# A change to a kernel

A Trainium2 kernel in raw Bass. Each change is traced through the code before it is run; then its result is given, and at the end why.

## The inputs

From the reference program:

~~~python
kernel_name = 'mk_conv_seq_d4_conv_nhwc768_r2_fec910'
~~~

The reference program's inputs, by name, type and shape:

~~~text
x: float32 [2, 64, 64, 384]
L0_conv_w1: float32 [2, 8, 48, 48]
L0_conv_b1: float32 [2, 8, 48]
L0_conv_w2: float32 [2, 8, 48, 48]
L0_conv_b2: float32 [2, 8, 48]
L1_conv_w1: float32 [2, 8, 48, 48]
L1_conv_b1: float32 [2, 8, 48]
L1_conv_w2: float32 [2, 8, 48, 48]
L1_conv_b2: float32 [2, 8, 48]
L2_conv_w1: float32 [8, 48, 48, 2]
L2_conv_b1: float32 [8, 48, 2]
L2_conv_w2: float32 [8, 48, 48, 2]
L2_conv_b2: float32 [8, 48, 2]
L3_conv_w1: float32 [2, 8, 48, 48]
L3_conv_b1: float32 [2, 8, 48]
L3_conv_w2: float32 [2, 8, 48, 48]
L3_conv_b2: float32 [2, 8, 48]
~~~

## The kernel

This version passes the check below. Parts that the changes do not touch are left out, as marked.

~~~python
import numpy as np
B, H, W, C = 2, 64, 64, 384
NB = 8
BS = C // NB
P = 128
NT = C // P
HP = H // 2
KW = W // 2 + 1
Q = 64
TOK = H * W
BANK = 512
BANKS = 8
ONE = BS
HALF = 64
MROWS = HALF + BS
LAMBDA = 0.01
S1_GROUP = 3
S1_UNITS = -(-HP // S1_GROUP)
# ... lines 19 to 29 stand in the diff
PREP_OPERANDS, PREP_STEPS = 6, 10
TAIL = 5 * INV_UNITS
def group(n, size, total):
    return n * size, min(size, total - n * size)
def forward_order():
    s1 = [[("S1", t, g) for g in range(S1_UNITS)] for t in range(NT)]
# ... lines 36 to 47 stand in the diff
        if n < STEPS:
            mid += [("S2", n, u) for u in range(s2_units(n))]
        for lag, s in ((1, "S3"), (2, "S4")):
            if 0 <= n - lag < STEPS:
                mid += [(s, n - lag, 0), (s, n - lag, 1)]
    return forward_order() + mid + inverse_order()
def hartley_order():
    def cols(m):
# ... lines 56 to 73 left out
        self.order = order
        self.unit, self.by, self.emptied = {}, {}, {}
        self.vec = self.act = 0
        for n, key in enumerate(order):
# ... lines 78 to 104 left out
    rows = np.array([2 * hp + j for j in range(2) for hp in range(HP)])
# ... lines 106 to 138 left out
    parts = {"identity": np.eye(P), "dft_w": dft_w, "dft_h": dft_h, "dft_h_uv": dft_h_uv, "inv_h": inv_h,
             "inv_h_dht": inv_h_dht, "inv_w": inv_w, "inv_w_dht": inv_w_dht}
    parts = {n: a.reshape(P, -1).astype(np.float32) for n, a in parts.items()}
    return parts, fwd_c.reshape(P, -1).astype(np.float32), inv_c.reshape(P, -1).astype(np.float32)
def build(nc, x, consts, fwd_c_dram, inv_c_dram, conv_w3, conv_w4, conv_bias, l1_w3, l1_w3_bias, l1_q, l1_e, l1_t,
# ... lines 144 to 152 left out
    with ctx:
        def sb(name, shape):
            return ctx.enter_context(nc.sbuf_tensor(name, shape, F32))
        def sem(name):
            return ctx.enter_context(nc.semaphore(name))
# ... lines 158 to 161 left out
        second_in = dram("second_in", (TOK, C))
        l1_first = dram("l1_first", (MROWS, NB * MROWS))
        l1_second = dram("l1_second", (MROWS, NB * HALF))
        X = sb("X", [P, NT, HP, P])
        mid = sb("mid", [P, NB * HALF * KW])
        D = sb("D", [P, KW, C])
        ring = sb("ring", [P, 2 * P * KW])
# ... lines 169 to 171 left out
        Bm = mid[:, 0:KW * C].rearrange("p (k c) -> p k c", c=C)
        tables = mid[:, KW * C:KW * C + (NT + NB // 2) * C]
        warm = sb("warm", [P, 2 + NT])
        def cst(name):
            at, n = const_at[name]
# ... lines 177 to 180 left out
        def E(t):
            at = (t % 2) * P * HP
# ... lines 183 to 185 left out
        def in_ring(sizes):
            at, views = 0, []
            for n in sizes:
                views.append(ring[:, at:at + n])
                at += n
            assert at <= 2 * P * KW
            return views
# ... lines 193 to 202 stand in the diff
        w3_l1 = w3_l1.rearrange("p (b r) -> p b r", r=MROWS)
        w4_l1 = w4_l1.rearrange("p (b r) -> p b r", r=HALF)
        fwd_c = tables[:, 0:NT * C].rearrange("p (t c) -> p t c", c=C)
        inv_c = tables[:, NT * C:].rearrange("p (g c) -> p g c", c=C)
        def tile_in_D(t):
            return Dflat[:, t * HP * P:(t + 1) * HP * P]
        def tile_in_X(t):
            return X[:, t].rearrange("p h c -> p (h c)")
        Dflat = D[:, :, :].rearrange("p k c -> p (k c)")
        Xflat = X[:, :, :, :].rearrange("p t h c -> p (t h c)")
        prep, at = {}, 0
        for name, n in (("v0", NB * MROWS), ("v1", NB * MROWS), ("v", NB * MROWS), ("q0", NB * MROWS), ("q1", NB * MROWS),
# ... lines 215 to 217 left out
            at += n
        bank = [ctx.enter_context(nc.psum_tensor(f"bank{i}", [P, BANK], F32)) for i in range(BANKS)]
        filled = sem("filled")
        vec_emptied = sem("vec_emptied")
        act_emptied = sem("act_emptied")
# ... lines 223 to 228 stand in the diff
        prep_product = sem("prep_product")
        prep_stored = sem("prep_stored")
        weights_loaded = sem("weights_loaded")
# ... lines 232 to 238 stand in the diff
        x_free = [sem(f"x_free{t}") for t in range(NT)]
        residual = sem("residual")
        residual_halved = sem("residual_halved")
        pads_zeroed = sem("pads_zeroed")
        pads_written = sem("pads_written")
        flipped_loaded = [sem(f"flipped_loaded{n}") for n in range(2)]
        flipped_placed = sem("flipped_placed")
# ... lines 246 to 251 stand in the diff
            def __init__(self, layer, plan, fills, vec, act, copies=None):
                self.copies = copies
                self.layer, self.plan = layer, plan
# ... lines 255 to 259 left out
            def bank(self, key):
                return bank[self.plan.unit[key] % BANKS]
            def fill_of(self, key):
                return self.fills + self.plan.unit[key] + 1
            def wait_filled(self, eng, key):
                eng.wait_ge(filled, self.fill_of(key))
            def wait_emptied(self, eng, *keys):
                for engine, emptied, before in (("vec", vec_emptied, self.vec), ("act", act_emptied, self.act)):
                    counts = [self.plan.emptied[key] for key in keys if self.plan.by[key] == engine]
                    if counts:
                        eng.wait_ge(emptied, before + max(counts))
# ... lines 271 to 279 stand in the diff
            return Pass(1, dht, i * dht.fills + 2 * conv.fills, i * dht.vec + 2 * conv.vec,
                        i * dht.act + 2 * conv.act, i * NT + (B + 1) * NT)
        def pass_l23(i, layer):
            n = layer - 2
# ... lines 284 to 289 left out
        def clips_before(i, layer):
# ... lines 291 to 294 left out
            return i * (2 * CLIPS) + (2 * PAIRS + layer * CLIPS)
        block = ctx.enter_context(nc.Block())
        @block.sync
        def _(sp):
# ... lines 299 to 307 stand in the diff
            for i in range(B):
                if i > 0:
                    sp.wait_ge(filled, pass_l0(i).fills - TAIL)
                for t in range(NT):
                    load(x[i], t)
# ... lines 313 to 325 stand in the diff
                if i > 0:
# ... lines 327 to 333 stand in the diff
                for m in range(PAIRS):
                    if m >= 2:
                        sp.wait_ge(flipped_placed, i * PAIRS + m - 1)
                    k0, nk = group(m, 2, KW)
                    for k in range(nk):
                        sp.dma_start(flipped[m % 2][k * H:(k + 1) * H], image[:, (W - k0 - k) % W]
# ... lines 340 to 353 stand in the diff
        @block.gpsimd
        def _(pool):
            pool.wait_ge(prep_v_loaded, 2 * 16)
            v0, v1, v = (prep[n].rearrange("p (b r) -> p b r", r=MROWS) for n in ("v0", "v1", "v"))
# ... lines 358 to 363 left out
            nc.gpsimd.tensor_scalar(prep["v"][0:MROWS], prep["v"][0:MROWS], 0.5, None,
                                    ALU.mult).then_inc(prep_v_step, 1)
            pool.wait_ge(prep_v_step, 5)
            pool.wait_ge(prep_step, PREP_STEPS)
            pool.dma_start(l1_first, prep["v"][0:MROWS]).then_inc(prep_stored, 16)
            pool.dma_start(l1_second, prep["w4"][0:MROWS]).then_inc(prep_stored, 16)
            pool.wait_ge(prep_stored, 32)
            pool.dma_start(l1_first[ONE:ONE + 1], l1_w3_bias).then_inc(prep_stored, 16)
# ... lines 372 to 390 stand in the diff
                    pool.wait_ge(filled, p.fills)
                nc.gpsimd.memset(Bpad[:, :, :, BS:], 0.0).then_inc(pads_zeroed, 1)
            pool.wait_ge(prep_stored, 48)
            free_tiles(0)
            for i in range(B):
                zero_pads(pass_l0(i))
                store(pass_l0(i), after_l0[i], i + 1)
            store_second(1, B + 1)
            for i in range(B):
                p = pass_l1(i)
                for m in range(PAIRS):
                    k0, nk = group(m, 2, KW)
                    columns = [sum(group(n, 2, KW)[1] for n in range(m % 2, end, 2)) for end in (m + 1, PAIRS)]
                    pool.wait_ge(flipped_loaded[m % 2], 16 * (i * columns[1] + columns[0]))
                    if m >= 2:
                        p.wait_filled(pool, ("TJ", m - 2, 1))
                    n = nk * H
                    nc.gpsimd.tensor_copy(
                        J[m % 2][0:n, :, HALF:MROWS].rearrange("p b (t c) -> p b t c", t=NT),
                        flipped[m % 2][0:n].rearrange("p (t b c) -> p b t c", t=NT, b=NB)).then_inc(flipped_placed, 1)
# ... lines 411 to 413 left out
            for i in range(B):
# ... lines 415 to 417 left out
                p.wait_filled(pool, ("S1", NT - 1, S1_UNITS - 1))
                nc.gpsimd.tensor_scalar(X[:, :, :, :].rearrange("p t h c -> p (t h c)"),
                                        X[:, :, :, :].rearrange("p t h c -> p (t h c)"), 0.5, None,
                                        ALU.mult).then_inc(residual_halved, 1)
                store(pass_l23(i, 3), out[i], B + 4 + i)
        @block.tensor
        def _(pe):
            def forward(p, x_ready):
# ... lines 426 to 436 stand in the diff
                            mm = nc.tensor.matmul(p.bank(key)[:, k * n:(k + 1) * n], lhsT, dft_w,
# ... lines 438 to 444 stand in the diff
                        k0, nk = group(g, T_GROUP, KW)
                        for k in range(nk):
                            mm = nc.tensor.transpose(p.bank(key)[:, k * P:(k + 1) * P], A(t)[:, :, k0 + k], identity)
                        mm.then_inc(filled, 1)
                s1(0)
                s1(1)
                t1(0)
                s1(2)
                t1(1)
# ... lines 454 to 465 stand in the diff
                            n = rhs.shape[1]
                            mm = nc.tensor.matmul(p.bank(key)[:, at:at + n], D[:, k, t * P:(t + 1) * P], rhs,
                                                  start=True, stop=True)
# ... lines 469 to 475 stand in the diff
                        for k in range(T_GROUP):
                            mm = nc.tensor.transpose(p.bank(key)[:, k * P:(k + 1) * P], E(t)[:, :, u * T_GROUP + k],
# ... lines 478 to 484 stand in the diff
                        nc.tensor.matmul(p.bank(key)[:, :], p.inv_w, G(t)[:, u * BANK:(u + 1) * BANK],
                                         start=True, stop=True).then_inc(filled, 1)
                s5(0)
                s5(1)
# ... lines 489 to 493 left out
                s6(1)
                s6(2)
            def mlp(p, i):
                def s2(n):
# ... lines 498 to 505 stand in the diff
                        mm.then_inc(filled, 1)
                def s3(n):
                    a, _, nk = step_of(n)
                    p.wait_emptied(pe, ("S2", n, s2_units(n) - 1))
# ... lines 510 to 515 left out
                def s4(n):
                    a, _, nk = step_of(n)
                    for b in range(2):
                        key = ("S4", n, b)
# ... lines 520 to 528 stand in the diff
                pe.wait_ge(pads_zeroed, passes + 1)
                for n in range(STEPS + 2):
                    if n < STEPS:
# ... lines 532 to 538 left out
            def hartley(p, i):
                def f2(m):
                    k0, nk = group(m, 2, KW)
                    pe.wait_ge(folded, i * PAIRS + (m + 1))
                    for k in range(nk):
                        key = ("F2", m, k)
                        p.wait_bank(pe, key)
                        for t in range(NT):
                            mm = nc.tensor.matmul(p.bank(key)[:, t * P:(t + 1) * P], Bm[:, k0 + k, t * P:(t + 1) * P],
                                                  dft_h_uv, start=True, stop=True)
                        mm.then_inc(filled, 1)
                def cf(m):
# ... lines 551 to 553 left out
                    for t in range(NT):
                        mm = nc.tensor.matmul(p.bank(key)[0:nk * H, 0:C], UV[:, t, 0:nk * H], fwd_c[:, t],
                                              start=t == 0, stop=t == NT - 1)
                    mm.then_inc(filled, 1)
                def tj(m):
                    p.wait_emptied(pe, ("CF", m))
                    pe.wait_ge(flipped_placed, i * PAIRS + (m + 1))
                    for half in range(2):
                        key = ("TJ", m, half)
                        p.wait_bank(pe, key)
                        for b in range(4):
                            mm = nc.tensor.transpose(p.bank(key)[0:MROWS, b * P:(b + 1) * P], J[m % 2][:, half * 4 + b],
                                                     identity)
                        mm.then_inc(filled, 1)
                def h1(m):
                    nk = group(m, 2, KW)[1]
                    for half in range(2):
                        key = ("H1", m, half)
                        p.wait_bank(pe, key)
                        p.wait_emptied(pe, ("TJ", m, half))
# ... lines 574 to 577 left out
                        mm.then_inc(filled, 1)
                def h2(m):
# ... lines 580 to 582 left out
                    for b in range(NB):
                        row, g = b % 2 * HALF, b // 2
                        mm = nc.tensor.matmul(p.bank(key)[row:row + HALF, g * P:g * P + nk * H], w4_l1[0:MROWS, b],
                                              hid[b // 4][0:MROWS, b % 4 * P:b % 4 * P + nk * H],
                                              start=True, stop=True)
                    mm.then_inc(filled, 1)
                def ci(m):
                    p.wait_emptied(pe, ("H2", m))
                    n = group(m, 2, KW)[1] * H
                    for part, cols in (("even", slice(0, EVEN)), ("odd", slice(EVEN, C))):
                        key = ("CI", m, part)
                        p.wait_bank(pe, key)
                        for g in range(NB // 2):
                            mm = nc.tensor.matmul(p.bank(key)[0:n, 0:cols.stop - cols.start],
                                                  shrunk[m % 2][:, g * P:g * P + n], inv_c[:, g, cols],
                                                  start=g == 0, stop=g == NB // 2 - 1)
                        mm.then_inc(filled, 1)
# ... lines 600 to 615 left out
                p.wait_emptied(pe, ("CI", PAIRS - 1, "even"))
                p.wait_emptied(pe, ("CI", PAIRS - 1, "odd"))
            pe.wait_ge(prep_step, PREP_OPERANDS)
            for b in range(NB):
                mm = nc.tensor.matmul(bank[BANKS - 1][0:MROWS, b * BS:(b + 1) * BS],
                                      prep["q"][0:BS, b * MROWS:(b + 1) * MROWS], prep["e"][0:BS, b * BS:(b + 1) * BS],
                                      start=True, stop=True)
            mm.then_inc(prep_product, 1)
            pe.wait_ge(consts_loaded, 16)
# ... lines 625 to 651 stand in the diff
                stage, t, g = key
                p.wait_filled(eng, key)
                if stage == "S1":
                    h0, nh = group(g, S1_GROUP, HP)
                    dst = A(t)[:, :, :].rearrange("p (a h) k -> p h a k", h=HP)[:, h0:h0 + nh]
                    src = p.bank(key)[:, 0:nh * 4 * KW].rearrange("p (h a k) -> p h a k", a=4, k=KW)
                else:
                    k0, nk = group(g, T_GROUP, KW)
                    if p.layer == 1:
                        dst = Bm[:, k0:k0 + nk, t * P:(t + 1) * P]
                        src = p.bank(key)[:, 0:nk * P].rearrange("p (k c) -> p k c", c=P)
                    else:
# ... lines 664 to 669 stand in the diff
                    continue
                stage, t, u = key
                p.wait_filled(eng, key)
                if stage == "S5":
                    dst = E(t).rearrange("p (j q) h -> p q j h", j=2)[:, 8 * u:8 * u + 8]
                    copy(dst, p.bank(key)[:, :].rearrange("p (q j h) -> p q j h", j=2, h=HP)).then_inc(emptied, 1)
                elif stage == "T2":
                    copy(G(t)[:, u * BANK:(u + 1) * BANK], p.bank(key)[:, :]).then_inc(emptied, 1)
                else:
                    rows4 = X[:, t, 4 * u:4 * u + 4].rearrange("p h c -> p (h c)")
                    nc.vector.scalar_tensor_tensor(out=rows4, in0=p.bank(key)[:, :], scalar=p.scale_out, in1=rows4,
                                                   op0=ALU.mult, op1=ALU.add).then_inc(emptied, 1)
        @block.scalar
        def _(act):
            def copy(dst, src):
                return nc.scalar.activation(dst, src, ACT.Copy)
            def mlp(p, i):
                for n in range(STEPS + 1):
                    if n < STEPS:
# ... lines 689 to 695 stand in the diff
                                    "p (k a h) -> p k a h", a=2, h=H)
                                for ri in range(2):
                                    lo = b * BANK + at * H
                                    dst = modes[n % 2][ri * HALF:(ri + 1) * HALF, lo:lo + cols * H]
                                    moved = nc.scalar.activation(dst.rearrange("p (k h) -> p k h", h=H),
                                                                 src[:, :, ri], ACT.Copy, scale=p.scale_in)
                            moved.then_inc(act_emptied, 1)
                    if n == 0:
                        act.wait_ge(weights_loaded, mlp_passes_before(i, p.layer) * 48 + 48)
                    if n > 0:
                        a, _, nk = step_of(n - 1)
# ... lines 707 to 712 left out
            def hartley(p, i):
                def f2(m):
                    for k in range(group(m, 2, KW)[1]):
                        key = ("F2", m, k)
                        p.wait_filled(act, key)
                        cols = slice(k * H, (k + 1) * H)
                        src = p.bank(key)[:, 0:NT * P].rearrange("p (t a n) -> p t a n", a=2, n=H)
                        copy(UV[HALF:P, 0, cols], src[HALF:P, 0, 1]).then_inc(v_placed, 1)
# ... lines 721 to 723 left out
                        act.wait_ge(v_placed, i * KW + (2 * m + k + 1))
                        copy(UV[HALF:MIDDLE, 0, cols], src[HALF:MIDDLE, 0, 0]).then_inc(act_emptied, 1)
                def ci(m):
                    key = ("CI", m, "even")
                    p.wait_filled(act, key)
                    k0, nk = group(m, 2, KW)
                    for k in range(nk):
                        src, dst = p.bank(key)[k * H:(k + 1) * H, 0:EVEN], D[0:H, k0 + k]
# ... lines 732 to 734 left out
                        last = copy(dst[:, C - 1:2 * P - 1:-1], src[:, MIDDLE:])
                    last.then_inc(act_emptied, 1)
                f2(0)
                for m in range(PAIRS):
                    n = group(m, 2, KW)[1] * H
                    for half in range(2):
                        key = ("TJ", m, half)
                        p.wait_filled(act, key)
                        copy(pair[half][0:MROWS].rearrange("p (b n) -> p b n", n=P)[:, :, 0:n],
                             p.bank(key)[0:MROWS].rearrange("p (b n) -> p b n", n=P)[:, :, 0:n]).then_inc(act_emptied, 1)
# ... lines 745 to 754 left out
                    if m > 0:
                        ci(m - 1)
# ... lines 757 to 765 stand in the diff
            nc.scalar.activation(warm[:, 1:2], warm[:, 0:1], ACT.Relu).then_inc(act_emptied, 1)
            with act.Fori(0, B) as i:
                p = pass_l0(i)
                empty_forward(p, act, "act", copy, act_emptied)
# ... lines 770 to 783 left out
        def _(vec):
            def copy(dst, src):
                return nc.vector.tensor_copy(dst, src)
            def clip_to(p, key, held, src, clips, done):
                p.wait_filled(vec, key)
                if done is not None:
                    vec.wait_ge(vec_emptied, p.vec + done)
                nc.vector.tensor_scalar(held, src, -LAMBDA, LAMBDA, ALU.max, ALU.min).then_inc(clipped, 1)
                vec.wait_ge(clipped, clips)
            def set_signs(p, i):
                vec.wait_ge(weights_loaded, mlp_passes_before(i, p.layer) * 48 + 48)
                for w, end in ((w3, P), (w4, MROWS)):
                    nc.vector.tensor_scalar(w[HALF:end, :, 0:BS], w[HALF:end, :, 0:BS], -1.0, None,
# ... lines 797 to 805 stand in the diff
                if copy_input is not None:
                    for t in range(NT):
                        copy_input(t)
                vec.wait_ge(residual, p.copies)
                clips = clips_before(i, p.layer)
# ... lines 811 to 829 stand in the diff
                p.wait_filled(vec, ("T1", NT - 1, T1_UNITS - 1))
                both = ring[:, NT * P:NT * P + 2 * NB * MROWS].rearrange("p (b r) -> p b r", r=MROWS)
                nc.vector.memset(both[:, :, ONE:ONE + 1], 1.0).then_inc(pads_written, 1)
                nc.vector.memset(both[:, :, ONE + 1:HALF], 0.0).then_inc(pads_written, 1)
                def cf(m):
                    key, n = ("CF", m), group(m, 2, KW)[1] * H
                    p.wait_filled(vec, key)
                    copy(J[m % 2][0:n, :, 0:BS],
                         p.bank(key)[0:n, 0:C].rearrange("p (b c) -> p b c", c=BS)).then_inc(vec_emptied, 1)
                def ci(m):
                    key = ("CI", m, "odd")
                    p.wait_filled(vec, key)
                    k0, nk = group(m, 2, KW)
                    for k in range(nk):
                        src, dst = p.bank(key)[k * H:(k + 1) * H, 0:C - EVEN], D[H:P, k0 + k]
                        copy(dst[:, MIDDLE:P], src[:, 0:P - MIDDLE])
                        copy(dst[:, 2 * P:], src[:, P - MIDDLE:])
                        nc.vector.tensor_scalar(dst[:, P - MIDDLE:0:-1], src[:, 0:P - MIDDLE], -1.0, None, ALU.mult)
                        last = nc.vector.tensor_scalar(dst[:, 2 * P - 1:P - 1:-1], src[:, P - MIDDLE:], -1.0, None,
                                                       ALU.mult)
                    last.then_inc(vec_emptied, 1)
                def fold(m):
                    k0, nk = group(m, 2, KW)
                    b = Bm[:, k0:k0 + nk]
                    ranges = ((b[:, :, 1:P - MIDDLE + 1], b[:, :, P - 1:MIDDLE - 1:-1]),
                              (b[:, :, P:2 * P], b[:, :, C - 1:2 * P - 1:-1]))
                    for low, high in ranges:
                        nc.vector.tensor_tensor(high, low, high, ALU.subtract).then_inc(subtracted, 1)
                    vec.wait_ge(subtracted, i * (2 * PAIRS) + (2 * m + 2))
                    for low, high in ranges:
# ... lines 860 to 866 stand in the diff
                for t in range(NT):
                    copy_input(t)
                vec.wait_ge(residual, p.copies)
                for c in (0, MIDDLE - 1):
                    nc.vector.memset(D[H:P, :, c:c + 1], 0.0)
                for m in range(PAIRS):
                    if m + 1 < PAIRS:
                        cf(m + 1)
                    if m + 2 < PAIRS:
                        fold(m + 2)
                    key, n = ("H2", m), group(m, 2, KW)[1] * H
                    src, held, dst = (v.rearrange("p (g n) -> p g n", n=P)[:, :, 0:n]
                                      for v in (p.bank(key)[:, :], clip_l1, shrunk[m % 2]))
                    clip_to(p, key, held, src, clips + (m + 1), p.plan.emptied[("H2", m - 1)] if m else None)
                    nc.vector.tensor_tensor(dst, src, held, ALU.subtract).then_inc(vec_emptied, 1)
                    if m > 0:
                        ci(m - 1)
                ci(PAIRS - 1)
# ... lines 885 to 894 stand in the diff
                                                   op0=ALU.mult, op1=ALU.add).then_inc(differed[t], 1)
            nc.vector.memset(warm[:, 0:1], 0.0).then_inc(vec_emptied, 1)
            steps = 0
            def step(ins):
                nonlocal steps
                steps += 1
                ins.then_inc(prep_step, 1)
            def after_steps():
# ... lines 903 to 909 stand in the diff
            step(nc.vector.tensor_tensor(prep["e"][0:BS], prep["e0"][0:BS], prep["e1"][0:BS], ALU.subtract))
            after_steps()
            step(nc.vector.tensor_scalar(q[0:BS, :, 0:BS], q[0:BS, :, 0:BS], 0.5, None, ALU.mult))
            step(nc.vector.tensor_scalar(q[0:BS, :, HALF:], q[0:BS, :, HALF:], 0.5, None, ALU.mult))
            step(nc.vector.scalar_tensor_tensor(out=prep["e"][0:BS], in0=prep["e"][0:BS], scalar=0.5,
# ... lines 915 to 920 stand in the diff
            step(nc.vector.tensor_scalar(t0[HALF:MROWS], t0[HALF:MROWS], 0.5, None, ALU.mult))
            after_steps()
# ... lines 923 to 928 left out
            with vec.Fori(0, B) as i:
                p = pass_l0(i)
                empty_forward(p, vec, "vec", copy, vec_emptied)
                mlp(p, i, lambda t: copy_residual(p, t, i + 1, i * 16 + 16, 0))
                empty_inverse(p, vec, "vec", copy, vec_emptied)
            mix(1, pass_l0(1))
            with vec.Fori(0, B) as i:
                p = pass_l1(i)
                empty_forward(p, vec, "vec", copy, vec_emptied)
                hartley(p, i, lambda t: copy_residual(p, t, i + (B + 2), i * 16 + 16 * (B + 1), 1))
                empty_inverse(p, vec, "vec", copy, vec_emptied)
            mix(2, pass_l1(1))
            with vec.Fori(0, B) as i:
                p = pass_l23(i, 2)
                empty_forward(p, vec, "vec", copy, vec_emptied)
                mlp(p, i, lambda t: copy_residual(p, t, i + (B + 4), i * 16 + 16 * (2 * B + 1), 2))
# ... lines 945 to 956 left out
        for rows, first, second in ((0, 0, 1), (HALF, 1, 0)):
# ... lines 958 to 996 left out
    parts, fwd_c, inv_c = constants()
    const_at, at = {}, 0
# ... lines 999 to 1022 left out
~~~

## The check

Each version is built for the chip and then run in the instruction-level simulator with its race detector on. The run must end, and the outputs must be finite and agree with the reference within bounds. A version can fail by a data race, a semaphore race, a deadlock, NaN or inf, wrong values, a read of memory that it has not written, or a refusal by the build. The simulator fills memory that was never written with NaN and refuses most reads of bytes that still belong to an earlier tile.

## Change 1, to the kernel above

~~~diff
--- before.py
+++ after.py
@@ -19,11 +19,12 @@
 T_GROUP = BANK // P
 T1_UNITS = -(-KW // T_GROUP)
 M_GROUP = BANK // H
-M_GROUPS = -(-KW // M_GROUP)
-STEPS = NB // 2 * M_GROUPS
-GROUP_ORDER = [0, 1, 2, M_GROUPS - 1, 3]
+M_SIZES = [M_GROUP, M_GROUP, 6, 6, 5]
+STEPS = NB // 2 * len(M_SIZES)
 TB = BS // NT
 INV_UNITS = Q * H // BANK
+S5_ORDER = [*range(1, INV_UNITS), 0]
+TILE_PARTS = 4
 PAIRS = -(-KW // 2)
 EVEN = C // 2 + 1
 MIDDLE = P // 2 + 1
@@ -36,12 +37,16 @@
     t1 = [[("T1", t, g) for g in range(T1_UNITS)] for t in range(NT)]
     return s1[0] + s1[1] + t1[0] + s1[2] + t1[1] + t1[2]
 def inverse_order():
-    s5, t2, s6 = ([[(s, t, u) for u in range(INV_UNITS)] for t in range(NT)] for s in ("S5", "T2", "S6"))
+    s5, t2, s6 = ([[(s, t, u) for u in units] for t in range(NT)]
+                  for s, units in (("S5", S5_ORDER), ("T2", range(INV_UNITS)), ("S6", range(INV_UNITS))))
     return s5[0] + s5[1] + t2[0] + s5[2] + t2[1] + s6[0] + t2[2] + s6[1] + s6[2]
 def step_of(n):
-    return (n % (NB // 2), *group(GROUP_ORDER[n // (NB // 2)], M_GROUP, KW))
+    g = n // (NB // 2)
+    return n % (NB // 2), sum(M_SIZES[:g]), M_SIZES[g]
 def s2_units(n):
     return -(-step_of(n)[2] // T_GROUP)
+def s2_group(n, u):
+    return group(u, -(-step_of(n)[2] // s2_units(n)), step_of(n)[2])
 def conv_order():
     mid = []
     for n in range(STEPS + 2):
@@ -193,10 +198,12 @@
         W3, W4 = NB * MROWS, NB * 2 * BS
         modes0, modes1, hidden0, hidden1, clip0, clip1, w3, w4, bias = in_ring([2 * BANK] * 4 + [M_GROUP * BS] * 2 + [W3, W4, NB])
         modes, hidden, clip = (modes0, modes1), (hidden0, hidden1), (clip0, clip1)
+        assert 4 * 2 * BANK + 2 * M_GROUP * BS >= P * KW
         w3 = w3.rearrange("p (b r) -> p b r", r=MROWS)
         w4 = w4.rearrange("p (b r) -> p b r", r=2 * BS)
         UV, J0, J1, pair0, pair1, hid0, hid1, shrunk0, shrunk1, clip_l1, w3_l1, w4_l1, flipped0, flipped1 = in_ring(
             [NT * P, NB * MROWS, NB * MROWS] + [BANK] * 7 + [NB * MROWS, NB * HALF, C, C])
+        assert NT * P + 2 * NB * MROWS + 7 * BANK >= P * KW
         UV = UV.rearrange("p (t n) -> p t n", n=P)
         J = [v.rearrange("p (b r) -> p b r", r=MROWS) for v in (J0, J1)]
         pair, hid, shrunk, flipped = (pair0, pair1), (hid0, hid1), (shrunk0, shrunk1), (flipped0, flipped1)
@@ -223,6 +230,7 @@
         clipped = sem("clipped")
         consts_loaded = sem("consts_loaded")
         prep_loaded = sem("prep_loaded")
+        prep_t_loaded = sem("prep_t_loaded")
         prep_v_loaded = sem("prep_v_loaded")
         prep_v_step = sem("prep_v_step")
         prep_step = sem("prep_step")
@@ -232,7 +240,7 @@
         weights_signed = sem("weights_signed")
         tables_loaded = sem("tables_loaded")
         l1_weights_loaded = sem("l1_weights_loaded")
-        x_loaded = [sem(f"x_loaded{t}") for t in range(NT)]
+        x_loaded = [[sem(f"x_loaded{t}_{c}") for c in range(TILE_PARTS if t == 0 else 1)] for t in range(NT)]
         mixed = [sem(f"mixed{t}") for t in range(NT)]
         differed = [sem(f"differed{t}") for t in range(NT)]
         stored = [sem(f"stored{t}") for t in range(NT)]
@@ -246,6 +254,9 @@
         subtracted = sem("subtracted")
         folded = sem("folded")
         v_placed = sem("v_placed")
+        STORE = 16 * TILE_PARTS
+        def part_rows(c):
+            return slice(c * HP // TILE_PARTS, (c + 1) * HP // TILE_PARTS)
         def rows(a):
             return a.rearrange("(h p) c -> p h c", p=P)
         class Pass:
@@ -271,9 +282,8 @@
             def wait_bank(self, pe, key, *others):
                 n = self.plan.unit[key] - BANKS
                 self.wait_emptied(pe, *others, *([self.plan.order[n]] if n >= 0 else []))
-            def wait_both(self, eng, stage, t, last):
-                self.wait_emptied(eng, (stage, t, last - 1))
-                self.wait_emptied(eng, (stage, t, last))
+            def wait_all(self, eng, stage, t):
+                self.wait_emptied(eng, *[key for key in self.plan.order if key[:2] == (stage, t)])
         def pass_l0(i):
             return Pass(0, conv, i * conv.fills, i * conv.vec, i * conv.act, i * NT + NT)
         def pass_l1(i):
@@ -299,9 +309,11 @@
             sp.dma_start(const[:, :], consts).then_inc(consts_loaded, 16)
             def load(src, t):
                 dst = tile_in_D(t).rearrange("p (h c) -> p h c", c=P)
-                sp.dma_start(dst, rows(src)[:, :, t * P:(t + 1) * P]).then_inc(x_loaded[t], 16)
+                for c, loaded in enumerate(x_loaded[t]):
+                    h = part_rows(c) if t == 0 else slice(0, HP)
+                    sp.dma_start(dst[:, h], rows(src)[:, h, t * P:(t + 1) * P]).then_inc(loaded, 16)
             def load_weights(p, n):
-                p.wait_filled(sp, ("T1", NT - 1, T1_UNITS - 1))
+                p.wait_filled(sp, ("T1", 1, T1_UNITS - 1))
                 sp.dma_start(w3, conv_w3[n]).then_inc(weights_loaded, 16)
                 sp.dma_start(w4[0:MROWS], conv_w4[n]).then_inc(weights_loaded, 16)
                 sp.dma_start(bias[0:MROWS], conv_bias[n]).then_inc(weights_loaded, 16)
@@ -313,13 +325,13 @@
                 load_weights(pass_l0(i), 0)
             sp.wait_ge(filled, pass_l1(0).fills - TAIL)
             for t in range(NT):
-                sp.wait_ge(stored[t], 16)
+                sp.wait_ge(stored[t], STORE)
                 load(after_l0[0], t)
             sp.wait_ge(filled, 2 * conv.fills)
             sp.dma_start(tables[:, 0:NT * C], fwd_c_dram).then_inc(tables_loaded, 16)
             sp.dma_start(tables[:, NT * C:], inv_c_dram).then_inc(tables_loaded, 16)
             for t in range(NT):
-                sp.wait_ge(stored[t], 16 * (B + 1))
+                sp.wait_ge(stored[t], STORE * (B + 1))
             sp.wait_ge(prep_stored, 48)
             for i in range(B):
                 p = pass_l1(i)
@@ -327,7 +339,7 @@
                     sp.wait_ge(filled, p.fills - TAIL)
                     for t in range(NT):
                         load(second_in, t)
-                p.wait_filled(sp, ("T1", NT - 1, T1_UNITS - 1))
+                p.wait_filled(sp, ("T1", 1, T1_UNITS - 1))
                 sp.dma_start(w3_l1[0:MROWS].rearrange("p b r -> p (b r)"), l1_first).then_inc(l1_weights_loaded, 16)
                 sp.dma_start(w4_l1[0:MROWS].rearrange("p b r -> p (b r)"), l1_second).then_inc(l1_weights_loaded, 16)
                 image = after_l0[i].rearrange("(h w) c -> h w c", w=W)
@@ -340,14 +352,14 @@
                                      ).then_inc(flipped_loaded[m % 2], 16)
             sp.wait_ge(filled, pass_l23(0, 2).fills - TAIL)
             for t in range(NT):
-                sp.wait_ge(stored[t], 16 * (B + 2))
+                sp.wait_ge(stored[t], STORE * (B + 2))
                 load(l1_sum, t)
             for i in range(B):
                 p = pass_l23(i, 2)
                 if i > 0:
                     sp.wait_ge(filled, p.fills - TAIL)
                     for t in range(NT):
-                        sp.wait_ge(stored[t], 16 * (B + 3))
+                        sp.wait_ge(stored[t], STORE * (B + 3))
                         load(second_in, t)
                 load_weights(p, 1)
                 load_weights(pass_l23(i, 3), 2)
@@ -372,19 +384,22 @@
             def free_tiles(stores):
                 for t in range(NT):
                     if stores > 0:
-                        pool.wait_ge(stored[t], 16 * stores)
+                        pool.wait_ge(stored[t], STORE * stores)
                     nc.gpsimd.memset(warm[:, 2 + t:3 + t], 0.0).then_inc(x_free[t], 1)
-            def store_tile(dst, t):
-                pool.dma_start(rows(dst)[:, :, t * P:(t + 1) * P], X[:, t]).then_inc(stored[t], 16)
+            def store_part(dst, t, c):
+                h = part_rows(c)
+                pool.dma_start(rows(dst)[:, h, t * P:(t + 1) * P], X[:, t, h]).then_inc(stored[t], 16)
             def store(p, dst, stores):
                 for t in range(NT):
-                    p.wait_emptied(pool, ("S6", t, INV_UNITS - 1))
-                    store_tile(dst, t)
+                    for c in range(TILE_PARTS):
+                        p.wait_emptied(pool, ("S6", t, (c + 1) * INV_UNITS // TILE_PARTS - 1))
+                        store_part(dst, t, c)
                 free_tiles(stores)
             def store_second(n, stores):
                 for t in range(NT):
                     pool.wait_ge(differed[t], n)
-                    store_tile(second_in, t)
+                    for c in range(TILE_PARTS):
+                        store_part(second_in, t, c)
                 free_tiles(stores)
             def zero_pads(p):
                 if p.fills > 0:
@@ -426,11 +441,14 @@
                 pe.wait_ge(vec_emptied, p.vec)
                 pe.wait_ge(act_emptied, p.act)
                 def s1(t):
-                    x_ready(t)
+                    parts = 0
                     for g in range(S1_UNITS):
                         key = ("S1", t, g)
+                        h0, nh = group(g, S1_GROUP, HP)
+                        while parts < len(x_loaded[t]) and (t > 0 or part_rows(parts).start < h0 + nh):
+                            x_ready(t, parts)
+                            parts += 1
                         p.wait_bank(pe, key)
-                        h0, nh = group(g, S1_GROUP, HP)
                         for k in range(nh):
                             n = 4 * KW
                             lhsT = X[:, t, h0 + k] if p.layer == 3 else tile_in_D(t)[:, (h0 + k) * P:(h0 + k + 1) * P]
@@ -438,7 +456,7 @@
                                                   start=True, stop=True)
                         mm.then_inc(filled, 1)
                 def t1(t):
-                    p.wait_both(pe, "S1", t, S1_UNITS - 1)
+                    p.wait_all(pe, "S1", t)
                     for g in range(T1_UNITS):
                         key = ("T1", t, g)
                         p.wait_bank(pe, key)
@@ -454,12 +472,12 @@
                 t1(2)
             def inverse(p):
                 def s5(t):
-                    for u in range(INV_UNITS):
+                    for u in S5_ORDER:
                         key = ("S5", t, u)
-                        last = {0: STEPS - NB // 2 - 1, GROUP_ORDER[-1] * M_GROUP // 4: STEPS - 1}
-                        early = t == 0 and p.layer != 1 and u in last
-                        p.wait_bank(pe, key, *([("S4", last[u], 1)] if early else []))
                         kws = [0, KW - 1, 1, 2, 3] if u == 0 else range(4 * u, 4 * u + 4)
+                        steps = [n for n in range(STEPS) if n % (NB // 2) == NB // 2 - 1
+                                 and step_of(n)[1] <= max(kws)]
+                        p.wait_bank(pe, key, *([("S4", steps[-1], 1)] if t == 0 and p.layer != 1 else []))
                         at = 0
                         for k in kws:
                             rhs = p.inv_h[:, 2 * H:3 * H] if k in (0, KW - 1) else p.inv_h[:, 0:2 * H]
@@ -469,7 +487,7 @@
                             at += n
                         mm.then_inc(filled, 1)
                 def t2(t):
-                    p.wait_both(pe, "S5", t, INV_UNITS - 1)
+                    p.wait_all(pe, "S5", t)
                     for u in range(INV_UNITS):
                         key = ("T2", t, u)
                         p.wait_bank(pe, key)
@@ -478,7 +496,7 @@
                                                      identity)
                         mm.then_inc(filled, 1)
                 def s6(t):
-                    p.wait_both(pe, "T2", t, INV_UNITS - 1)
+                    p.wait_all(pe, "T2", t)
                     for u in range(INV_UNITS):
                         key = ("S6", t, u)
                         p.wait_bank(pe, key)
@@ -498,8 +516,9 @@
                     a, k0, nk = step_of(n)
                     for u in range(s2_units(n)):
                         key = ("S2", n, u)
-                        p.wait_bank(pe, key, *([("T1", NT - 1, k0 // T_GROUP + u)] if a == 0 else []))
-                        at, cols = group(u, T_GROUP, nk)
+                        at, cols = s2_group(n, u)
+                        units = sorted({(k0 + at) // T_GROUP, (k0 + at + cols - 1) // T_GROUP})
+                        p.wait_bank(pe, key, *([("T1", NT - 1, g) for g in units] if a == 0 else []))
                         for k in range(cols):
                             mm = nc.tensor.matmul(p.bank(key)[:, k * P:(k + 1) * P], Bpair[:, k0 + at + k, a], dft_h,
                                                   start=True, stop=True)
@@ -520,9 +539,8 @@
                         p.wait_bank(pe, key)
                         p.wait_emptied(pe, ("S3", n, b))
                         for k in range(-(-nk // 2)):
-                            tok = min(P, nk * H)
-                            mm = nc.tensor.matmul(p.bank(key)[0:tok, k * 2 * BS:(k + 1) * 2 * BS],
-                                                  hidden[n % 2][0:MROWS, b * BANK + k * P:b * BANK + k * P + tok],
+                            mm = nc.tensor.matmul(p.bank(key)[:, k * 2 * BS:(k + 1) * 2 * BS],
+                                                  hidden[n % 2][0:MROWS, b * BANK + k * P:b * BANK + (k + 1) * P],
                                                   w4[0:MROWS, 2 * a + b], start=True, stop=True)
                         mm.then_inc(filled, 1)
                 passes = mlp_passes_before(i, p.layer)
@@ -625,27 +643,27 @@
             pe.wait_ge(prep_step, PREP_STEPS)
             with pe.Fori(0, B) as i:
                 p = pass_l0(i)
-                forward(p, lambda t: pe.wait_ge(x_loaded[t], i * 16 + 16))
+                forward(p, lambda t, c: pe.wait_ge(x_loaded[t][c], i * 16 + 16))
                 mlp(p, i)
                 inverse(p)
-            def joined(t, n, loads):
-                pe.wait_ge(mixed[t], n)
-                pe.wait_ge(x_loaded[t], loads)
+            def joined(t, c, n, loads):
+                pe.wait_ge(mixed[t], (n - 1) * len(x_loaded[t]) + c + 1)
+                pe.wait_ge(x_loaded[t][c], loads)
             with pe.Fori(0, B) as i:
                 p = pass_l1(i)
-                forward(p, lambda t: joined(t, 1, i * 16 + 16 * (B + 1)))
+                forward(p, lambda t, c: joined(t, c, 1, i * 16 + 16 * (B + 1)))
                 hartley(p, i)
                 inverse(p)
             with pe.Fori(0, B) as i:
                 p = pass_l23(i, 2)
-                forward(p, lambda t: joined(t, 2, i * 16 + 16 * (2 * B + 1)))
+                forward(p, lambda t, c: joined(t, c, 2, i * 16 + 16 * (2 * B + 1)))
                 mlp(p, i)
                 inverse(p)
                 p = pass_l23(i, 3)
-                forward(p, lambda t: None)
+                forward(p, lambda t, c: None)
                 mlp(p, i)
                 inverse(p)
-        def empty_forward(p, eng, me, copy, emptied):
+        def empty_forward(p, eng, me, copy, emptied, between=None):
             for key in p.plan.order:
                 if key[0] not in ("S1", "T1") or p.plan.by[key] != me:
                     continue
@@ -664,6 +682,8 @@
                         dst = Bpad[:, k0:k0 + nk, :, t * TB:(t + 1) * TB]
                         src = p.bank(key)[:, 0:nk * P].rearrange("p (k b c) -> p k b c", b=NB, c=TB)
                 copy(dst, src).then_inc(emptied, 1)
+                if between is not None:
+                    between(key)
         def empty_inverse(p, eng, me, copy, emptied):
             for key in p.plan.order:
                 if key[0] not in ("S5", "T2", "S6") or p.plan.by[key] != me:
@@ -689,7 +709,7 @@
                         _, _, nk = step_of(n)
                         for u in range(s2_units(n)):
                             key = ("S2", n, u)
-                            at, cols = group(u, T_GROUP, nk)
+                            at, cols = s2_group(n, u)
                             p.wait_filled(act, key)
                             for b in range(2):
                                 src = p.bank(key)[b * HALF:(b + 1) * HALF, 0:cols * P].rearrange(
@@ -757,9 +777,12 @@
                 ci(PAIRS - 1)
             for n in range(2):
                 act.dma_start(prep[f"q{n}"][0:BS], l1_q[n]).then_inc(prep_loaded, 16)
-                act.dma_start(prep[f"e{n}"][0:BS], l1_e[n]).then_inc(prep_loaded, 16)
-                act.dma_start(prep[f"t{n}"][0:MROWS], l1_t[n]).then_inc(prep_loaded, 16)
-            act.dma_start(prep["d"][0:BS], l1_e[2]).then_inc(prep_loaded, 16)
+            for n, name in enumerate(("e0", "e1", "d")):
+                act.dma_start(prep[name][0:BS], l1_e[n]).then_inc(prep_loaded, 16)
+            for n in range(2):
+                act.dma_start(prep[f"t{n}"][0:MROWS], l1_t[n]).then_inc(prep_t_loaded, 16)
+            for loaded in x_loaded[0]:
+                act.wait_ge(loaded, 16)
             for n in range(2):
                 act.dma_start(prep[f"v{n}"][0:MROWS], l1_w3[n]).then_inc(prep_v_loaded, 16)
             act.wait_ge(vec_emptied, 1)
@@ -797,9 +820,10 @@
                                             ALU.mult).then_inc(weights_signed, 1)
             def copy_residual(p, t, frees, loads, mixes):
                 vec.wait_ge(x_free[t], frees)
-                vec.wait_ge(x_loaded[t], loads)
+                for loaded in x_loaded[t]:
+                    vec.wait_ge(loaded, loads)
                 if mixes:
-                    vec.wait_ge(mixed[t], mixes)
+                    vec.wait_ge(mixed[t], mixes * len(x_loaded[t]))
                 nc.vector.tensor_copy(tile_in_X(t), tile_in_D(t)).then_inc(residual, 1)
             def mlp(p, i, copy_input=None):
                 set_signs(p, i)
@@ -811,19 +835,20 @@
                 Dtiles = D[:, :, :].rearrange("p k (t b c) -> p k t b c", t=NT, b=NB)
                 for n in range(STEPS):
                     a, k0, nk = step_of(n)
-                    pairs, parts = -(-nk // 2), min(2, nk)
+                    pairs = -(-nk // 2)
                     for b in range(2):
                         key = ("S4", n, b)
                         cols = pairs * 2 * BS
-                        src, held = p.bank(key)[0:parts * H, 0:cols], clip[b][0:parts * H, 0:cols]
+                        src, held = p.bank(key)[:, 0:cols], clip[b][:, 0:cols]
                         clip_to(p, key, held, src, clips + (2 * n + b + 1),
                                 p.plan.emptied[("S4", n - 1, b)] if n else None)
                         src, held = (v.rearrange("p (k a t c) -> p k a t c", a=2, t=NT, c=TB) for v in (src, held))
-                        for part in range(parts):
-                            half = slice(part * H, (part + 1) * H)
+                        for part in range(2):
+                            half, n_of_part = slice(part * H, (part + 1) * H), (nk + 1 - part) // 2
                             for ri in range(2):
                                 dst = Dtiles[ri * H:(ri + 1) * H, k0 + part:k0 + nk:2, :, 2 * a + b]
-                                moved = nc.vector.tensor_tensor(dst, src[half, :, ri], held[half, :, ri], ALU.subtract)
+                                moved = nc.vector.tensor_tensor(dst, src[half, 0:n_of_part, ri], held[half, 0:n_of_part, ri],
+                                                                ALU.subtract)
                         moved.then_inc(vec_emptied, 1)
             def hartley(p, i, copy_input):
                 clips = clips_before(i, 1)
@@ -860,7 +885,7 @@
                         last = nc.vector.scalar_tensor_tensor(out=low, in0=low, scalar=2.0, in1=high,
                                                               op0=ALU.mult, op1=ALU.subtract)
                     last.then_inc(folded, 1)
-                p.wait_both(vec, "T1", NT - 1, T1_UNITS - 1)
+                p.wait_all(vec, "T1", NT - 1)
                 fold(0)
                 fold(1)
                 cf(0)
@@ -885,10 +910,14 @@
             def mix(n, last):
                 for t in range(NT):
                     last.wait_emptied(vec, ("S6", t, INV_UNITS - 1))
-                    vec.wait_ge(x_loaded[t], 16 * (B * n + 1))
-                    nc.vector.tensor_tensor(tile_in_D(t), tile_in_D(t), tile_in_X(t), ALU.add).then_inc(mixed[t], 1)
+                    for c, loaded in enumerate(x_loaded[t]):
+                        vec.wait_ge(loaded, 16 * (B * n + 1))
+                        h = part_rows(c) if t == 0 else slice(0, HP)
+                        d = tile_in_D(t)[:, h.start * P:h.stop * P]
+                        nc.vector.tensor_tensor(d, d, tile_in_X(t)[:, h.start * P:h.stop * P],
+                                                ALU.add).then_inc(mixed[t], 1)
                 for t in range(NT):
-                    vec.wait_ge(mixed[t], n)
+                    vec.wait_ge(mixed[t], n * len(x_loaded[t]))
                     if n == 1:
                         vec.wait_ge(x_free[t], B + 1)
                     nc.vector.scalar_tensor_tensor(out=tile_in_X(t), in0=tile_in_X(t), scalar=-2.0, in1=tile_in_D(t),
@@ -903,7 +932,7 @@
                 vec.wait_ge(prep_step, steps)
             def blocks(name, r):
                 return prep[name].rearrange("p (b r) -> p b r", r=r)
-            vec.wait_ge(prep_loaded, 7 * 16)
+            vec.wait_ge(prep_loaded, 5 * 16)
             q0, q1, q = (blocks(n, MROWS) for n in ("q0", "q1", "q"))
             step(nc.vector.tensor_tensor(q[0:BS, :, 0:HALF], q0[0:BS, :, 0:HALF], q1[0:BS, :, 0:HALF], ALU.add))
             step(nc.vector.tensor_tensor(q[0:BS, :, HALF:], q0[0:BS, :, HALF:], q1[0:BS, :, HALF:], ALU.subtract))
@@ -915,6 +944,7 @@
                                                 in1=prep["d"][0:BS], op0=ALU.mult, op1=ALU.add))
             assert steps == PREP_OPERANDS
             t0, t1 = prep["t0"], prep["t1"]
+            vec.wait_ge(prep_t_loaded, 2 * 16)
             step(nc.vector.tensor_tensor(t0[0:MROWS], t0[0:MROWS], t1[0:MROWS], ALU.add))
             step(nc.vector.memset(prep["w4"][0:MROWS], 0.0))
             after_steps()
~~~

### Trace

1. Hunks in order.
 - Constants: `M_SIZES` = [8, 8, 6, 6, 5], `S5_ORDER` = 1..7, 0, `TILE_PARTS` = 4.
 - `inverse_order`, `step_of`, `s2_group`: S5 order, step starts, S2 split.
 - Ring asserts: weights must start at or above P*KW = 4224.
 - Semaphores: `prep_t_loaded` is new, `x_loaded[0]` becomes four semaphores, and there are `STORE` = 64 and `part_rows`.
 - `wait_both` becomes `wait_all`.
 - Sync queue: x loads of tile 0 in four parts. The `load_weights` wait and the layer 1 weight wait move from ("T1", 2, 8) to ("T1", 1, 8). Stored counts are scaled.
 - Pool: stores in four parts.
 - PE: S1 part waits, T1/T2/S6 `wait_all`, S5 early waits, S2 units, S4 full 128 rows, `joined`.
 - Emptying: `between` hook, act S2 columns.
 - Act prep DMAs are reordered, with a wait on `x_loaded[0]`.
 - Vec: residual waits, S4 slices, `mix` in parts, prep counts 5 and 2.

2. Step sizes. The sum is 33 = KW and the starts are 0, 8, 16, 22, 28. STEPS stays 4*5 = 20. `s2_units` is 2 for 8, 6 and 5. `s2_group` gives 4+4, 3+3 and 3+2. For a = 0, group 3, u = 0 the columns are 22..24, so the T1 units are {5, 6}, both waited. For group 4, u = 1 the columns are 31 and 32, units {7, 8}. Act reads `cols*P` and writes at `b*BANK + at*H` with the same helper, so the columns tile 0..nk*64. This closes.

3. S4 with nk = 5. PE runs k = 0..2, and the third product reads hidden columns 256..383, while step 16 supplies 0..319. Could 320..383 be unwritten? Steps of 8 and 6 columns wrote both hidden buffers up to at least 384 earlier, so those bytes are finite. The output rows they feed are dropped: `n_of_part` is (5+1-0)//2 = 3 and (5+1-1)//2 = 2, matching `k0+part:k0+nk:2` (28, 30, 32 and 29, 31). For nk = 6 both are 3. The clip width of 3*96 = 288 is within 384. This closes.

4. S5. Plan and PE both iterate `S5_ORDER`, so units and banks agree. The early waits are u = 1 (max 7) step 3; u = 2, 3 step 7; u = 4 step 11; u = 5 (20..23, start 22 included) step 15; u = 6 step 15; u = 7 and u = 0 (max 32) step 19. Each covers the columns read, and the vec count is cumulative, so earlier pairs are covered. Later tiles follow on PE. `wait_all` takes the maximum count per engine over a stage and tile, so moving unit 0 last is harmless.

5. Split loads. Tile 0 parts are 8 rows each. Group 2 covers rows 6..8, so part 1 (start 8 < 9) is waited. The last group covers 30..31 and all four parts have been waited by then (24 < 27 at group 8). Each part semaphore has one DMA per round, so 16*i+16 needs the full increment. `mixed[0]` rises 4 per mix, and `joined` asks for (n-1)*4 + c + 1. This closes.

6. Split stores. Part c covers rows 8c..8c+7. S6 unit u writes rows 4u..4u+3, so the wait on unit 2(c+1)-1 is right if both emptying engines are covered. The S6 branch is written only with `nc.vector`, so vec order covers earlier units. Four DMAs share `stored[t]`, but consumers wait for whole multiples of 64, and `free_tiles` waits the total before the next store round. The Trainium skill's DMA page warns about shared semaphores at intermediate values; only totals are used here.

7. Prep. `prep_loaded` gets q0, q1, e0, e1, d = 5 increments; `prep_t_loaded` gets two. `act.wait_ge(loaded, 16)` depends only on sync's first loads, which wait for nothing printed from act. No cycle shows.

8. Earlier weight loads, mlp layers. The ring has 2*4224 = 8448 columns. A(t)'s definition is left out, but the asserts, the halves of `2 * P * KW` and the reuse order s1[0], s1[1], t1[0], s1[2] place A(0) and A(2) in 0..4223 and A(1) in 4224..8447. w3 starts at 4096 + 768 = 4864, inside A(1). After T1(1, 8) is filled, A(1) has been read. Modes lie in A(2), but act writes them only after an S2 fill, and PE issues T1(2) before S2; the Trainium skill's TensorE page says matmuls complete in program order. This closes.

9. Earlier layer 1 loads. w3_l1 starts at 384 + 2*896 + 7*512 = 5760, w4_l1 at 6656, flipped0 at 7168 and flipped1 at 7552, ending at 7936. All are in A(1), so these DMA destinations are safe. But the moved wait also gated what follows in sync: the image line, then `for m in range(PAIRS)`, where the flipped loads for m = 0 and 1 have no other wait. What does the arrival of flipped data release?

10. It releases Pool: `pool.wait_ge(flipped_loaded[m % 2], 16 * (...))`, then, for m >= 2 only, `p.wait_filled(pool, ("TJ", m - 2, 1))`, then `tensor_copy` into `J[m % 2][0:n, :, HALF:MROWS]`. For i = 0, m = 0: n = 128, wait 16*2 = 32, destination J0 at ring 384..1279. For m = 1: J1 at 1280..2175. Both lie in 0..4223, which is A(2).

11. Who still uses A(2) then? PE issues t1(1) and then t1(2); T1(2, 0..8) transposes `A(t)[:, :, k0 + k]` with t = 2, reading all of A(2). Sync was released by T1(1, 8), before any T1(2) unit. Does another wait order Pool behind T1(2, 8)? Pool's preceding work is `store_second(1, B + 1)` and `free_tiles`, tied to `differed` and `stored`, which come from vec's mix and the stores, not from T1(2). The vec memsets on `both` do wait ("T1", NT-1, T1_UNITS-1), confirming this region must wait for T1(2), but Pool waits on no semaphore of theirs (`pads_written` is absent from the Pool loop). The printed Pool loop has no left-out line between its header and the copy, and sync's lines 327 to 333 are all in the hunk.

12. Could the timing hide it? The flipped loads and Pool copy take some microseconds, while T1(2) has nine units waiting on bank emptying. Even if the copy came later in simulated time, no semaphore chain orders that write after the PE reads. Before the change, the wait on T1(2, 8) supplied the chain through sync, `flipped_loaded` and Pool. Now it is missing in both layer 1 passes for m = 0 and 1; for m >= 2 the TJ fill orders it.

13. The rest of the change traced clean; this is the fault met first. If the overlap is real, T1(2) transposes would also carry wrong values, but the detector should report the unordered pair first. The forecast is a data race in layer 1 between Pool's J0/J1 copy and PE's T1 reads of A(2).

Verdict before the run: it fails with a data race (chance of passing: 5 in 100).

### Result

The version failed with a data race.

~~~text
RaceCondition: Single-core race (core 0)
WRITE(ring) without proper synchronization with prior op READ(ring) which is PE instruction #1615, but this WRITE is only synchronized with PE instructions through #1614.
Prior Instruction I-2472 :  PE Matmult wait:S[act_emptied]>=R[PE_tmp_2469] out=[dt.float32@bank3_set:[[512, 128], [1, 128]]] in=[dt.float32@const_set:[[1156, 128], [1, 128]], dt.float32@ring_set:[[8448, 128], [33, 128]]] start_tensor_calc=True stop_tensor_calc=True is_transpose=True tile_size=(128, 128) tile_position=(0, 0) 
Current Instruction I-340 :  PL TensorCopy wait:S[flipped_loaded0]>=32 out=[dt.float32@ring_set+448:[[8448, 128], [112, 8], [1, 48]]] in=[dt.float32@ring_set+7168:[[8448, 128], [16, 8], [128, 3], [1, 16]]]  update:S[flipped_placed]++1
~~~

## Trying a fix

Trace steps 9 to 12 found this. PL's TensorCopy, waiting only `flipped_loaded0` at 32, writes J0's upper columns at ring+448, which is 384 + HALF; PE's transpose #1615 reads ring columns 0 to 4223, A(2), and synchronization ends at #1614. Pool's first two copies must wait for T1(2, 8).

~~~diff
--- before.py
+++ after.py
@@ -420,4 +420,6 @@
                     if m >= 2:
                         p.wait_filled(pool, ("TJ", m - 2, 1))
+                    else:
+                        p.wait_filled(pool, ("T1", NT - 1, T1_UNITS - 1))
                     n = nk * H
                     nc.gpsimd.tensor_copy(
~~~

For m = 0 and 1 Pool now waits until the last T1 transpose has filled its bank, so every read of A(2) precedes both J writes; later m have the TJ wait. The DMA loads stay early, since their destinations lie in A(1). No cycle shows, because T1 does not wait for `flipped_placed`. The remaining risk is a fault the race hid, in the split loads, the new step sizes or left-out lines. Chance of passing: 80 in 100.

The patched version passed the check.

The pass confirms that the added `else` wait cures the race in the simulator; it was not run on a chip. Pool gives up overlapping its first two copies of each layer 1 pass with T1 of tile 2. A wait before sync's flipped loads would serve too. The cause's "reads ring columns 0 to 4223, A(2)" is false: #1615 reads 128 columns, 0 to 4191 in steps of 33, and naming them A(2) rests on left-out lines.

## Why change 1 failed

The deciding rule, which the message applies, is that a write by one engine needs synchronization with every earlier read of the same bytes by another engine. Before the change, the sync queue's wait on `("T1", NT - 1, T1_UNITS - 1)` stood ahead of the flipped loads, so their arrival told Pool that T1 was over. A chip could be harmed: the overview page of the Trainium skill calls unsynced concurrent access to the same memory a real hazard, and late transposes could read J data.

The trace in hindsight. The forecast was right. Steps 9 to 11 decided it, and they hold. Recounted, the sizes, starts and wait counts of steps 2 to 7 hold as well.

Step 8 rested on the left-out definition of A(t); the message's `ring_set` read at offset 0 supports its placement of a tile in the low half. The first result could not settle whether the rest "traced clean". The patched version, which adds one wait and leaves the rest of the change in place, passed, so that reading is borne out in the simulator.

To carry over. When a wait on a DMA queue is moved earlier, follow every later DMA on that queue to the engines it releases, and check that each access they make to a reused region is still ordered after every earlier access that conflicts with it, by that wait or by another.
